# A change to a kernel

A Trainium2 kernel in Tile for eight cores. Each change is traced through the code before it is run; then its result is given, and at the end why.

## The inputs

From the reference program:

~~~python
kernel_name = 'mk_seq_postln_d1_jaxref_r4_756a73'
~~~

The reference program's inputs, by name, type and shape, before any split over the cores:

~~~text
L0_attn_batch: bfloat16 [16, 1024, 256]
L0_attn_W_qkv: bfloat16 [256, 768]
L0_attn_u_qkv: bfloat16 [768]
L0_attn_sigma_qkv: bfloat16 [1]
L0_attn_W_proj: bfloat16 [256, 256]
L0_attn_u_proj: bfloat16 [256]
L0_attn_sigma_proj: bfloat16 [1]
L0_ffn_weight_fp8: bfloat16 [256, 256]
L0_ffn_bias: bfloat16 [256]
L0_ffn_input_scale: bfloat16 [1]
L0_ffn_weight_scale: bfloat16 [1]
~~~

## The kernel

This version passes the check below.

~~~python
import numpy as np
import concourse.bass as bass
from concourse import mybir
from concourse.libnrt import PhysicalAddress, get_dma_mask_from_physical, logical_to_physical_core_id
F32 = mybir.dt.float32
BF16 = mybir.dt.bfloat16
I32 = mybir.dt.int32
ALU = mybir.AluOpType
ACTF = mybir.ActivationFunctionType
P = 128
D = 256
HEADS = 16
SEQ = 1024
NB = 2
NT = SEQ // P
EPS = 1e-5
CHUNKS = [(0, 0, 4), (0, 4, 4), (1, 0, 4), (1, 4, 3), (1, 7, 1)]
BANK = 512
def input_shard_spec():
    return {"L0_attn_batch": (("core_a", "core_b", "hbm"), None, None)}
def super_units(heads, qt0, nqt):
    units = []
    for i in range(0, len(heads), 2):
        pair = heads[i:i + 2]
        stream = []
        for h in pair:
            stream += [(h, kt, qt0 + j) for kt in range(qt0) for j in range(nqt)]
        rows = [[(h, qt0 + j, qt0 + q) for q in range(j, nqt)] for j in range(nqt) for h in pair]
        if nqt == 4:
            rows = rows[0:2] + [rows[2] + rows[6], rows[3] + rows[7], rows[4] + rows[5]]
        elif nqt == 3:
            rows = [rows[0] + rows[4], rows[1] + rows[5], rows[2] + rows[3]]
        for row in rows:
            stream += row
        assert len(stream) % 4 == 0
        for c in range(0, len(stream), 4):
            segs = []
            for h, kt, qt in stream[c:c + 4]:
                if segs and segs[-1][0] == h and segs[-1][1] == kt and segs[-1][2] + segs[-1][3] == qt:
                    segs[-1][3] += 1
                else:
                    segs.append([h, kt, qt, 1])
            units.append(segs)
    return units
def kernel(tc, ins, outs):
    nc = tc.nc
    x = ins["L0_attn_batch"]
    out = outs[0]
    par_np = np.zeros((P, 8), np.float32)
    for p in range(P):
        par_np[p, p // 16] = 1.0
    par_d = nc.inline_tensor(par_np, name="par_c")
    import contextlib
    with contextlib.ExitStack() as st:
        cpool = st.enter_context(tc.tile_pool(name="const", bufs=1))
        work = st.enter_context(tc.tile_pool(name="work", bufs=2))
        ppool = st.enter_context(tc.tile_pool(name="pp", bufs=6))
        spsum = st.enter_context(tc.tile_pool(name="spsum", bufs=1, space=bass.MemoryType.PSUM))
        mpsum = st.enter_context(tc.tile_pool(name="mpsum", bufs=3, space=bass.MemoryType.PSUM))
        xs = cpool.tile([P, NB * NT, D], BF16, name="xs")
        ident = cpool.tile([P, P], BF16, name="ident")
        par = cpool.tile([P, 8], F32, name="par")
        wqkv = cpool.tile([P, 2, 3 * D], BF16, name="wqkv")
        uq = cpool.tile([P, 3 * D], BF16, name="uq")
        wp = cpool.tile([P, 2, D], BF16, name="wp")
        up = cpool.tile([P, D], BF16, name="up")
        wf = cpool.tile([P, 2, D], BF16, name="wf")
        bias = cpool.tile([P, D], BF16, name="bias")
        scal = cpool.tile([P, 4], BF16, name="scal")
        xsrc = x.rearrange("b (t p) d -> p (b t) d", p=P)
        wsrc = ins["L0_attn_W_qkv"].rearrange("(c p) d -> p c d", p=P)
        nc.sync.dma_start(out=xs[:, 0:4, :], in_=xsrc[:, 0:4, :])
        nc.scalar.dma_start(out=uq[:], in_=ins["L0_attn_u_qkv"][:].partition_broadcast(P))
        nc.sync.dma_start(out=wqkv[:, 0, :], in_=wsrc[:, 0, :])
        nc.scalar.dma_start(out=wqkv[:, 1, :], in_=wsrc[:, 1, :])
        nc.sync.dma_start(out=par[:], in_=par_d[:, :])
        nc.sync.dma_start(out=scal[:, 0:1], in_=ins["L0_attn_sigma_qkv"][:].partition_broadcast(P))
        nc.gpsimd.memset(ident[:], 1.0)
        nc.gpsimd.affine_select(out=ident[:], in_=ident[:], pattern=[[1, P]], compare_op=ALU.is_equal, fill=0.0,
                                base=0, channel_multiplier=-1)
        warm = cpool.tile([P, 1], F32, name="warm")
        nc.vector.memset(warm[:], 0.0)
        nc.scalar.activation(warm[:], warm[:], ACTF.Exp)
        ones = cpool.tile([P, P], F32, name="ones")
        nc.vector.memset(ones[:], 1.0)
        nc.sync.dma_start(out=xs[:, 4:8, :], in_=xsrc[:, 4:8, :])
        nc.sync.dma_start(out=wp[:], in_=ins["L0_attn_W_proj"].rearrange("(c p) d -> p c d", p=P))
        nc.sync.dma_start(out=up[:], in_=ins["L0_attn_u_proj"][:].partition_broadcast(P))
        nc.sync.dma_start(out=scal[:, 1:2], in_=ins["L0_attn_sigma_proj"][:].partition_broadcast(P))
        nc.sync.dma_start(out=scal[:, 2:3], in_=ins["L0_ffn_input_scale"][:].partition_broadcast(P))
        nc.sync.dma_start(out=scal[:, 3:4], in_=ins["L0_ffn_weight_scale"][:].partition_broadcast(P))
        nc.sync.dma_start(out=wf[:], in_=ins["L0_ffn_weight_fp8"].rearrange("(c p) d -> p c d", p=P))
        nc.sync.dma_start(out=bias[:], in_=ins["L0_ffn_bias"][:].partition_broadcast(P))
        nc.sync.dma_start(out=xs[:, 8:16, :], in_=xsrc[:, 8:16, :])
        half = cpool.tile([P, 4], F32, name="half")
        nc.gpsimd.memset(half[:], 0.5)
        mhalf = cpool.tile([P, 4], F32, name="mhalf")
        nc.gpsimd.memset(mhalf[:], -0.5)
        xT = cpool.tile([P, 2, NB * SEQ], BF16, name="xT")
        qT = cpool.tile([P, 2, NB * SEQ], BF16, name="qT")
        kT = [cpool.tile([P, 2, NB * SEQ], BF16, name=f"kT{i}") for i in range(8)]
        v17 = cpool.tile([P, NB * NT, HEADS, 17], BF16, name="v17")
        nc.gpsimd.memset(v17[:, :, :, 16:17], 1.0)
        osb = cpool.tile([P, NB * NT, D], BF16, name="osb")
        every = nc.dram_tensor("every", [P, 7, NB * NT, D], BF16)
        def sigma(w, u, ncols, nm, pool, tag, act):
            wu = cpool.tile([P, 2], F32, name=f"wu_{nm}")
            for c in range(2):
                junk = work.tile([P, 3 * D], BF16, tag="junk", name="junk")
                nc.vector.scalar_tensor_tensor(
                    out=junk[:, :ncols], in0=w[:, c, :], scalar=1.0, in1=u[:],
                    op0=ALU.mult, op1=ALU.mult, accum_out=wu[:, c:c + 1])
            wub = cpool.tile([P, 2], BF16, name=f"wub_{nm}")
            nc.vector.tensor_copy(wub[:], wu[:])
            yield 2, 1.0, True
            nch = ncols // P
            ps = pool.tile([P, 512], F32, tag=tag, name="sig_ps")
            for j in range(nch):
                for c in range(2):
                    nc.tensor.matmul(ps[:, j:j + 1], lhsT=w[:, c, j * P:(j + 1) * P], rhs=wub[:, c:c + 1],
                                     start=(c == 0), stop=(c == 1))
            sq = cpool.tile([P, 2], F32, name=f"sq_{nm}")
            rsb = cpool.tile([P, 8], F32, name=f"rsb_{nm}")
            nc.vector.scalar_tensor_tensor(
                out=rsb[:, 6:8], in0=wub[:], scalar=1.0, in1=wub[:],
                op0=ALU.mult, op1=ALU.mult, accum_out=sq[:, 1:2])
            if act:
                nc.scalar.activation(rsb[:, :nch], ps[:, :nch], ACTF.Square, accum_out=sq[:, 0:1])
            else:
                nc.vector.tensor_copy(rsb[:, :nch], ps[:, :nch])
                nc.vector.scalar_tensor_tensor(
                    out=rsb[:, :nch], in0=rsb[:, :nch], scalar=1.0, in1=rsb[:, :nch],
                    op0=ALU.mult, op1=ALU.mult, accum_out=sq[:, 0:1])
            yield 1, 0.3, True
            tot = pool.tile([P, 512], F32, tag=tag, name="sig_tot")
            nc.tensor.matmul(tot[:, 0:2], lhsT=ones[:], rhs=sq[:], start=True, stop=True)
            r = cpool.tile([P, 1], F32, name=f"r_{nm}")
            nc.vector.reciprocal(r[:], tot[:, 0:1])
            ratio = cpool.tile([P, 1], F32, name=f"ratio_{nm}")
            nc.vector.tensor_tensor(ratio[:], tot[:, 1:2], r[:], op=ALU.mult)
            rat[nm] = ratio
            yield 1, 0.3
        rat = {}
        def k_mm(blk, g, pool, tag):
            tok = slice(blk * 512, (blk + 1) * 512)
            kp = pool.tile([P, 512], F32, tag=tag, name="k_ps")
            for h in range(2):
                nc.tensor.matmul(kp[:], lhsT=wqkv[:, h, D + g * P:D + (g + 1) * P], rhs=xT[:, h, tok],
                                 start=(h == 0), stop=(h == 1))
            kf = work.tile([P, 512], BF16, tag="kf", name="kf", bufs=3)
            return kp, kf
        def k_mask(blk, g, kf, which):
            tok = slice(blk * 512, (blk + 1) * 512)
            for a in which:
                nc.vector.tensor_scalar(kT[a][:, g, tok], kf[:], par[:, a:a + 1], None, op0=ALU.mult)
        def q_mm(blk, g, pool, tag):
            tok = slice(blk * 512, (blk + 1) * 512)
            qp = pool.tile([P, 512], F32, tag=tag, name="q_ps")
            for h in range(2):
                nc.tensor.matmul(qp[:], lhsT=wqkv[:, h, g * P:(g + 1) * P], rhs=xT[:, h, tok],
                                 start=(h == 0), stop=(h == 1))
            return qp
        def q_ev(blk, g, qp):
            tok = slice(blk * 512, (blk + 1) * 512)
            nc.vector.tensor_scalar(qT[:, g, tok], qp[:], qsc[:], None, op0=ALU.mult)
        def v_part(blk, tt, pool, tag, act):
            t0 = blk * 4
            vp = pool.tile([P, 2, D], F32, tag=tag, name="v_ps")
            for t in range(2):
                a = (t0 + tt * 2 + t) * P
                for h in range(2):
                    nc.tensor.matmul(vp[:, t, :], lhsT=xT[:, h, a:a + P], rhs=wqkv[:, h, 2 * D:3 * D],
                                     start=(h == 0), stop=(h == 1))
            o, i = (v17[:, t0 + tt * 2:t0 + tt * 2 + 2, :, 0:16], vp[:].rearrange("p t (h e) -> p t h e", h=HEADS))
            if act:
                nc.scalar.activation(o, i, ACTF.Copy)
            else:
                nc.vector.tensor_copy(o, i)
        def kq_gen(blk, g):
            kp, kf = k_mm(blk, g, mpsum, "m")
            nc.vector.tensor_copy(kf[:], kp[:])
            yield 1, 0.65
            for a in range(0, 8, 2):
                k_mask(blk, g, kf, (a, a + 1))
                yield 0, 0.5, a == 6
            q_ev(blk, g, q_mm(blk, g, mpsum, "m"))
            yield 1, 0.65, True
        def qkv_gen(blk):
            t0 = blk * 4
            tok = slice(blk * 512, (blk + 1) * 512)
            tp = mpsum.tile([P, 2, 512], BF16, tag="m", name="xt_ps")
            for h in range(2):
                for t in range(4):
                    nc.tensor.transpose(tp[:, h, t * P:(t + 1) * P], xs[:, t0 + t, h * P:(h + 1) * P], ident[:])
            for h in range(2):
                nc.vector.tensor_copy(xT[:, h, tok], tp[:, h, :])
            yield 2, 1.2, True
            for g in range(2):
                yield from kq_gen(blk, g)
            for tt in range(2):
                v_part(blk, tt, mpsum, "m", False)
                yield 1, 0.6, True
        M_ALL = {mybir.EngineType.PE, mybir.EngineType.Activation, mybir.EngineType.DVE}
        order = st.enter_context(tc.manual_schedule(engines=M_ALL))
        xt_a = spsum.tile([P, 3, 512], F32, tag="s0", name="xt_a")
        xt_b = spsum.tile([P, 2, 512], F32, tag="s1", name="xt_b")
        for h, tpp in enumerate((xt_a, xt_b)):
            tv = tpp[:, 0, :].bitcast(BF16)
            for t in range(4):
                nc.tensor.transpose(tv[:, t * P:(t + 1) * P], xs[:, t, h * P:(h + 1) * P], ident[:])
            if h == 0:
                nc.vector.tensor_copy(xT[:, h, 0:512], tv[:, 0:512])
            else:
                nc.scalar.activation(xT[:, h, 0:512], tv[:, 0:512], ACTF.Copy)
        sg = sigma(wqkv, uq, 3 * D, "qkv", mpsum, "m", True)
        kp0, kf0 = k_mm(0, 0, mpsum, "m")
        nc.scalar.activation(kf0[:], kp0[:], ACTF.Copy)
        next(sg)
        qp0 = xt_a[:, 1, :]
        for h in range(2):
            nc.tensor.matmul(qp0, lhsT=wqkv[:, h, 0:P], rhs=xT[:, h, 0:512], start=(h == 0), stop=(h == 1))
        next(sg)
        v_part(0, 0, mpsum, "m", True)
        v_part(0, 1, mpsum, "m", True)
        k_mask(0, 0, kf0, (0, 1, 2, 3, 4))
        next(sg)
        sig2 = cpool.tile([P, 1], F32, name="sig2")
        qsc = cpool.tile([P, 1], F32, name="qsc")
        nc.gpsimd.tensor_tensor(sig2[:], scal[:, 0:1], scal[:, 0:1], op=ALU.mult)
        nc.vector.scalar_tensor_tensor(out=qsc[:], in0=rat["qkv"][:], scalar=0.25, in1=sig2[:], op0=ALU.mult, op1=ALU.mult)
        nc.vector.tensor_scalar(qT[:, 0, 0:256], qp0[:, 0:256], qsc[:], None, op0=ALU.mult)
        nc.scalar.activation(qT[:, 0, 256:512], qp0[:, 256:512], ACTF.Copy, scale=qsc[:])
        k_mask(0, 0, kf0, (5, 6, 7))
        def rest0():
            yield from kq_gen(0, 1)
        s12 = cpool.tile([P, 1], F32, name="s12")
        sc_f = cpool.tile([P, 4], F32, name="sc_f")
        inv_is = cpool.tile([P, 1], F32, name="inv_is")
        eps2 = cpool.tile([P, 1], F32, name="eps2")
        bias_z = cpool.tile([P, D], F32, name="bias_z")
        wfT = cpool.tile([P, 2, D], BF16, name="wfT")
        fsc = sc_f[:, 3:4]
        def prep():
            yield from sigma(wp, up, D, "proj", mpsum, "m", False)
            nc.vector.tensor_copy(sc_f[:], scal[:])
            r12 = cpool.tile([P, 1], F32, name="r12")
            root = cpool.tile([P, 1], F32, name="root12")
            nc.vector.tensor_tensor(r12[:], rat["qkv"][:], rat["proj"][:], op=ALU.mult)
            nc.gpsimd.tensor_tensor(root[:], r12[:], half[:, 0:1], op=ALU.pow)
            yield 1, 0.2
            nc.vector.scalar_tensor_tensor(out=s12[:], in0=root[:], scalar=sc_f[:, 0:1], in1=sc_f[:, 1:2], op0=ALU.mult, op1=ALU.mult)
            ais = cpool.tile([P, 1], F32, name="ais")
            nc.vector.scalar_tensor_tensor(out=ais[:], in0=sc_f[:, 2:3], scalar=-1.0, in1=sc_f[:, 2:3], op0=ALU.mult, op1=ALU.max)
            nc.vector.reciprocal(inv_is[:], ais[:])
            nc.vector.scalar_tensor_tensor(out=eps2[:], in0=inv_is[:], scalar=EPS, in1=inv_is[:], op0=ALU.mult, op1=ALU.mult)
            nc.vector.tensor_scalar(bias_z[:], bias[:], inv_is[:], None, op0=ALU.mult)
            yield 0, 0.6, True
            wft_ps = mpsum.tile([P, 2, D], BF16, tag="m", name="wft_ps")
            for i in range(2):
                for o in range(2):
                    nc.tensor.transpose(wft_ps[:, i, o * P:(o + 1) * P], wf[:, o, i * P:(i + 1) * P], ident[:])
            nc.vector.tensor_copy(wfT[:], wft_ps[:])
            yield 1, 0.4
        class Chunk:
            pass
        def make_chunk(ci, b, qt0, nqt):
            ch = Chunk()
            ch.ci, ch.b, ch.qt0, ch.nqt = ci, b, qt0, nqt
            ch.attn = work.tile([P, 4, D], BF16, tag="attn", name="attn")
            hgs = [(0, 0), (0, 1), (1, 0), (1, 1)]
            per = max(1, min(4, 512 // (nqt * 4 * 17)))
            ch.supers = [hgs[i:i + per] for i in range(0, 4, per)]
            ch.units = []
            ch.avt = {}
            ch.left = {}
            for si, sup in enumerate(ch.supers):
                heads = [(g, a) for (g, sh) in sup for a in range(4 * sh, 4 * sh + 4)]
                us = super_units(heads, qt0, nqt)
                ch.units += [(si, u) for u in us]
                ch.left[si] = len(us)
            return ch
        class Grp:
            pass
        def emit_qk(G):
            ch = G.ch
            G.s_ps = spsum.tile([P, G.cap, 512], F32, tag="s%d" % (3 - G.cap), name="s_ps")
            for i, (si, segs) in enumerate(G.us):
                c0 = 0
                for ((g, a), kt, qlo, nq) in segs:
                    ktok = ch.b * SEQ + kt * P
                    qtok = ch.b * SEQ + qlo * P
                    nc.tensor.matmul(G.s_ps[:, i, c0:c0 + nq * P], lhsT=kT[a][:, g, ktok:ktok + P],
                                     rhs=qT[:, g, qtok:qtok + nq * P], start=True, stop=True)
                    c0 += nq * P
        def emit_exp(G):
            n = len(G.us)
            p_sb = ppool.tile([P, 3, 512], BF16, tag="p", name="p_sb")
            G.p_sb = p_sb
            nc.scalar.activation(p_sb[:, 0:n, :], G.s_ps[:, 0:n, :], ACTF.Exp)
            pos = []
            for i, (si, segs) in enumerate(G.us):
                c0 = 4 * i
                for (h, kt, qlo, nq) in segs:
                    if kt == qlo:
                        pos.append(c0)
                    c0 += nq
            pv = p_sb[:].rearrange("p c (j w) -> p (c j) w", w=P)
            while pos:
                n = 1
                if len(pos) > 1:
                    d = pos[1] - pos[0]
                    while n < len(pos) and pos[n] - pos[n - 1] == d:
                        n += 1
                v = pv[:, pos[0]:pos[n - 1] + 1:d, :] if n > 1 else pv[:, pos[0]:pos[0] + 1, :]
                nc.gpsimd.affine_select(out=v, in_=v, pattern=[[0, n], [1, P]],
                                        compare_op=ALU.is_ge, fill=0.0, base=0, channel_multiplier=-1)
                pos = pos[n:]
        def emit_av(G):
            ch = G.ch
            nqt, qt0, b = ch.nqt, ch.qt0, ch.b
            attn_v = ch.attn[:].rearrange("p t (g s x e) -> p t g s x e", g=2, s=2, x=4)
            done = 0.0
            for i, (si, segs) in enumerate(G.us):
                first = si not in ch.avt
                if first:
                    ch.avt[si] = mpsum.tile([P, nqt, len(ch.supers[si]), 4, 17], F32, tag="m", name="av_ps")
                av = ch.avt[si]
                ch.left[si] -= 1
                c0 = 0
                for bi, ((g, a), kt, qlo, nq) in enumerate(segs):
                    gi = ch.supers[si].index((g, a // 4))
                    for j in range(nq):
                        last = ch.left[si] == 0 and bi == len(segs) - 1 and j == nq - 1
                        nc.tensor.matmul(
                            av[:, qlo + j - qt0, gi, a % 4, :], lhsT=G.p_sb[:, i, c0:c0 + P],
                            rhs=v17[:, b * NT + kt, 8 * g + a, :],
                            start=first, stop=last, skip_group_check=True)
                        first = False
                        c0 += P
                if ch.left[si] == 0:
                    ng = len(ch.supers[si])
                    rec = work.tile([P, 64], F32, tag="rec", name="rec", bufs=4)
                    rv = rec[:, :nqt * ng * 4].rearrange("p (t g r) -> p t g r", t=nqt, g=ng)
                    for gj, (gg, ss) in enumerate(ch.supers[si]):
                        nc.vector.reciprocal(rv[:, :, gj, :], av[:, :, gj, :, 16])
                        nc.vector.tensor_tensor(
                            attn_v[:, 0:nqt, gg, ss, :, :], av[:, :, gj, :, 0:16],
                            rv[:, :, gj, :].unsqueeze(3).to_broadcast([P, nqt, 4, 16]), op=ALU.mult)
                        done += 0.2 + 0.09 * nqt
            return done
        def post(ci, b, qt0, nqt, attn):
            t0 = b * NT + qt0
            aT_ps = mpsum.tile([P, 2, 512], BF16, tag="m", name="aT_ps")
            for h in range(2):
                for t in range(nqt):
                    nc.tensor.transpose(aT_ps[:, h, t * P:(t + 1) * P], attn[:, t, h * P:(h + 1) * P], ident[:])
            aT = work.tile([P, 2, 512], BF16, tag="aT", name="aT")
            nc.vector.tensor_copy(aT[:, :, :nqt * P], aT_ps[:, :, :nqt * P])
            yield 2, 0.28 * nqt, True
            y = work.tile([P, 4, D], F32, tag="y", name="y")
            mv = work.tile([P, 4, 2], F32, tag="mv", name="mv")
            rstd = work.tile([P, 4], F32, tag="rstd", name="rstd")
            x1 = work.tile([P, 4, D], F32, tag="x1", name="x1")
            def norm_stats(src, eps, extra):
                bss = []
                for t in range(nqt):
                    bs = work.tile([P, 6], F32, tag="bs", name="bs", bufs=6)
                    nc.vector.bn_stats(out=bs[:], in_=src[:, t, :])
                    bss.append(bs)
                    if t < nqt - 1:
                        yield 0, 0.4
                for t in range(nqt):
                    nc.vector.bn_aggr(out=mv[:, t, :], in_=bss[t][:])
                nc.vector.tensor_scalar(rstd[:, :nqt], mv[:, :nqt, 1], eps, None, op0=ALU.add)
                nc.gpsimd.tensor_tensor(rstd[:, :nqt], rstd[:, :nqt], mhalf[:, :nqt], op=ALU.pow)
                yield 2, 0.6
                if extra:
                    nc.vector.tensor_scalar(rstd[:, :nqt], rstd[:, :nqt], inv_is[:], None, op0=ALU.mult)
            for tt in range(0, nqt, 2):
                n = min(2, nqt - tt)
                pj = mpsum.tile([P, 2, D], F32, tag="m", name="pj")
                for t in range(n):
                    for h in range(2):
                        nc.tensor.matmul(pj[:, t, :], lhsT=aT[:, h, (tt + t) * P:(tt + t + 1) * P], rhs=wp[:, h, :],
                                         start=(h == 0), stop=(h == 1))
                nc.vector.scalar_tensor_tensor(
                    out=y[:, tt:tt + n, :], in0=pj[:, :n, :], scalar=s12[:], in1=xs[:, t0 + tt:t0 + tt + n, :],
                    op0=ALU.mult, op1=ALU.add)
                yield 1, 0.33 * n, tt + 2 < nqt
            yield from norm_stats(y, EPS, True)
            xq = work.tile([P, 4, D], BF16, tag="xq", name="xq")
            pairs = [slice(t, min(t + 2, nqt)) for t in range(0, nqt, 2)]
            mags = [work.tile([P, 2, D], F32, tag="mag", name="mag") for _ in pairs]
            rqs = [work.tile([P, 2, D], F32, tag="rq", name="rq") for _ in pairs]
            for t in range(nqt):
                nc.vector.tensor_scalar(x1[:, t, :], y[:, t, :], mv[:, t, 0:1], rstd[:, t:t + 1],
                                        op0=ALU.subtract, op1=ALU.mult)
                if t % 2 == 1:
                    yield 0, 0.5
            for ts, mag in zip(pairs, mags):
                nn = ts.stop - ts.start
                nc.vector.tensor_scalar(mag[:, :nn, :].bitcast(I32), x1[:, ts, :].bitcast(I32), 0x7F800000, 0x00400000,
                                        op0=ALU.bitwise_and, op1=ALU.bitwise_or)
            yield 0, 0.7
            for ts, mag in zip(pairs, mags):
                nn = ts.stop - ts.start
                nc.vector.tensor_scalar(mag[:, :nn, :], mag[:, :nn, :], float(2 ** 20), 1.5 * 2 ** 14,
                                        op0=ALU.mult, op1=ALU.max)
            yield 0, 0.7
            for ts, mag, rq in zip(pairs, mags, rqs):
                nn = ts.stop - ts.start
                nc.vector.tensor_tensor(rq[:, :nn, :], x1[:, ts, :], mag[:, :nn, :], op=ALU.add)
                yield 0, 0.33 * nn
            for i, (ts, mag, rq) in enumerate(zip(pairs, mags, rqs)):
                nn = ts.stop - ts.start
                nc.vector.tensor_tensor(xq[:, ts, :], rq[:, :nn, :], mag[:, :nn, :], op=ALU.subtract)
                yield (2, 0.33 * nn, True) if i == len(pairs) - 1 else (0, 0.33 * nn)
            qT_ps = mpsum.tile([P, 2, 512], BF16, tag="m", name="qT_ps")
            for h in range(2):
                for t in range(nqt):
                    nc.tensor.transpose(qT_ps[:, h, t * P:(t + 1) * P], xq[:, t, h * P:(h + 1) * P], ident[:])
            xqT = work.tile([P, 2, 512], BF16, tag="xqT", name="xqT")
            nc.vector.tensor_scalar(xqT[:, :, :nqt * P], qT_ps[:, :, :nqt * P], 448.0, -448.0, op0=ALU.min, op1=ALU.max)
            for t in range(nqt):
                nc.gpsimd.tensor_tensor(x1[:, t, :], x1[:, t, :], bias_z[:], op=ALU.add)
            yield 2, 0.28 * nqt, True
            for tt in range(0, nqt, 2):
                n = min(2, nqt - tt)
                fp = mpsum.tile([P, 2, D], F32, tag="m", name="fp")
                for t in range(n):
                    for h in range(2):
                        nc.tensor.matmul(fp[:, t, :], lhsT=xqT[:, h, (tt + t) * P:(tt + t + 1) * P], rhs=wfT[:, h, :],
                                         start=(h == 0), stop=(h == 1))
                nc.vector.scalar_tensor_tensor(
                    out=y[:, tt:tt + n, :], in0=fp[:, :n, :], scalar=fsc, in1=x1[:, tt:tt + n, :],
                    op0=ALU.mult, op1=ALU.add)
                yield 1, 0.33 * n, tt + 2 < nqt
            yield from norm_stats(y, eps2[:], False)
            for t in range(nqt):
                nc.vector.tensor_scalar(osb[:, t0 + t, :], y[:, t, :], mv[:, t, 0:1], rstd[:, t:t + 1],
                                        op0=ALU.subtract, op1=ALU.mult)
            exchange(ci, b, qt0, nqt)
        outv = out.rearrange("(r b) (t p) d -> r b p t d", r=8, p=P)
        with tc.collective(replica_groups=[list(range(8))], shared_outs=[every[:]], sems=len(CHUNKS)) as cc:
            def exchange(ci, b, qt0, nqt):
                t0 = b * NT + qt0
                sl = slice(t0, t0 + nqt)
                for arm in tc.SwitchCoreId([mybir.EngineType.Pool, mybir.EngineType.SP], n=128):
                    rank = arm.logical % 8
                    base = arm.logical - rank
                    root = PhysicalAddress.from_phys(logical_to_physical_core_id(base, arm.node_id_4), node_id=arm.node_id_4)
                    if rank:
                        cc.remote_dma(every[:, rank - 1, sl, :], osb[:, sl, :], remote_sem=cc.sems[ci], pid=root.pnc,
                                      routing_id=root.rid, dma_engine_mask=get_dma_mask_from_physical(arm.pa.phys, root.phys))
                    else:
                        cc.wait_entry_barrier(synchronizes=[every[:]])
                        total = sum(bin(get_dma_mask_from_physical(
                            logical_to_physical_core_id(base + r, arm.node_id_4), root.phys)).count("1") for r in range(1, 8))
                        cc.wait_inc(cc.sems[ci], total, acquire=[every[:, :, sl, :]])
                        nc.sync.dma_start(out=outv[0, b, :, qt0:qt0 + nqt, :], in_=osb[:, sl, :])
                        for r in range(1, 8):
                            nc.sync.dma_start(out=outv[r, b, :, qt0:qt0 + nqt, :], in_=every[:, r - 1, sl, :])
            chunks = {}
            fill = []
            names = {}
            now = [0]
            def add(name, gen, pe=True):
                ent = [gen, now[0], name, pe]
                fill.append(ent)
                names[name] = ent
            budget = [0.0]
            pes = [0]
            def step(ent):
                try:
                    y_ = next(ent[0])
                    ent[1] = now[0] + y_[0]
                    ent[3] = len(y_) > 2 and y_[2]
                    budget[0] -= y_[1]
                    return True
                except StopIteration:
                    fill.remove(ent)
                    names.pop(ent[2], None)
                    return False
            def run_fill(width):
                budget[0] = min(budget[0] + width * 0.00075, 1.3)
                pes[0] = 1
                while budget[0] > 0:
                    for ent in list(fill):
                        if ent[1] <= now[0] and (pes[0] or not ent[3]):
                            pes[0] -= 1 if ent[3] else 0
                            step(ent)
                            break
                    else:
                        return
            def drain(name):
                while name in names:
                    step(names[name])
            seq = []
            for ci, (b, qt0, nqt) in enumerate(CHUNKS):
                chunks[ci] = ch = make_chunk(ci, b, qt0, nqt)
                for u in ch.units:
                    if seq and seq[-1].ch is ch and len(seq[-1].us) < seq[-1].cap:
                        seq[-1].us.append(u)
                    else:
                        G = Grp()
                        G.ch, G.us, G.cap = ch, [u], 2 if len(seq) % 2 else 3
                        seq.append(G)
            need = {1: "qkv1", 2: "qkv2", 3: "qkv3"}
            def qk(i):
                if i >= len(seq):
                    return
                G = seq[i]
                if G is not seq[0] and G.ch is not seq[i - 1].ch and G.ch.ci in need:
                    drain(need[G.ch.ci])
                if G.ch.ci == 0 and any(u[0] > 1 for u in G.us):
                    drain("rest0")
                emit_qk(G)
            add("rest0", rest0())
            add("qkv1", qkv_gen(1))
            add("prep", prep(), False)
            add("qkv2", qkv_gen(2))
            add("qkv3", qkv_gen(3))
            LAG = 2
            av_done = [0]
            def av_step(j):
                budget[0] -= emit_av(seq[j])
                pch = seq[j].ch
                if j + 1 < len(seq) and seq[j + 1].ch is not pch:
                    add(f"post{pch.ci}", post(pch.ci, pch.b, pch.qt0, pch.nqt, pch.attn))
                    fill.insert(sum(e[2].startswith("post") for e in fill[:-1]), fill.pop())
            qk(0)
            qk(1)
            for i, G in enumerate(seq):
                now[0] = i
                emit_exp(G)
                if i == 0:
                    run_fill(1536)
                qk(i + 2)
                if i % 2 and i > LAG:
                    av_step(i - LAG - 1)
                    av_step(i - LAG)
                    av_done[0] = i - LAG + 1
                run_fill(len(G.us) * 512)
            for j in range(av_done[0], len(seq)):
                av_step(j)
            while fill:
                step(fill[0])
            ch = seq[-1].ch
            for _ in post(ch.ci, ch.b, ch.qt0, ch.nqt, ch.attn):
                pass
~~~

## The check

Each version is built for the chip and then run in the instruction-level simulator with its race detector on. The run must end, and the outputs must be finite and agree with the reference within bounds. A version can fail by a data race, a semaphore race, a deadlock, NaN or inf, wrong values, a read of memory that it has not written, or a refusal by the build. The simulator fills memory that was never written with NaN and refuses most reads of bytes that still belong to an earlier tile. Tile gives a tile its slot at its first write; tiles of one tag take their slots in the order in which the code first writes them, while other ready work may be reordered; a deadlock over slots is found when the kernel is built.

## Change 1, to the kernel above

~~~diff
--- before.py
+++ after.py
@@ -14,24 +14,21 @@
 NB = 2
 NT = SEQ // P
 EPS = 1e-5
-CHUNKS = [(0, 0, 4), (0, 4, 4), (1, 0, 4), (1, 4, 3), (1, 7, 1)]
+CHUNKS = [(0, 0, 4), (0, 4, 4), (1, 0, 4), (1, 4, 2), (1, 6, 1), (1, 7, 1)]
+CAPS = (2, 2, 1)
 BANK = 512
 def input_shard_spec():
     return {"L0_attn_batch": (("core_a", "core_b", "hbm"), None, None)}
 def super_units(heads, qt0, nqt):
     units = []
-    for i in range(0, len(heads), 2):
-        pair = heads[i:i + 2]
-        stream = []
-        for h in pair:
-            stream += [(h, kt, qt0 + j) for kt in range(qt0) for j in range(nqt)]
-        rows = [[(h, qt0 + j, qt0 + q) for q in range(j, nqt)] for j in range(nqt) for h in pair]
+    m = 2 if nqt == 4 else 4
+    for i in range(0, len(heads), m):
+        some = heads[i:i + m]
+        full = [(h, kt, qt0 + j) for h in some for kt in range(qt0) for j in range(nqt)]
+        rows = [[(h, qt0 + j, qt0 + q) for q in range(j, nqt)] for j in range(nqt) for h in some]
         if nqt == 4:
             rows = rows[0:2] + [rows[2] + rows[6], rows[3] + rows[7], rows[4] + rows[5]]
-        elif nqt == 3:
-            rows = [rows[0] + rows[4], rows[1] + rows[5], rows[2] + rows[3]]
-        for row in rows:
-            stream += row
+        stream = [blk for row in rows for blk in row] + full
         assert len(stream) % 4 == 0
         for c in range(0, len(stream), 4):
             segs = []
@@ -54,7 +51,7 @@
     with contextlib.ExitStack() as st:
         cpool = st.enter_context(tc.tile_pool(name="const", bufs=1))
         work = st.enter_context(tc.tile_pool(name="work", bufs=2))
-        ppool = st.enter_context(tc.tile_pool(name="pp", bufs=6))
+        ppool = st.enter_context(tc.tile_pool(name="pp", bufs=9))
         spsum = st.enter_context(tc.tile_pool(name="spsum", bufs=1, space=bass.MemoryType.PSUM))
         mpsum = st.enter_context(tc.tile_pool(name="mpsum", bufs=3, space=bass.MemoryType.PSUM))
         xs = cpool.tile([P, NB * NT, D], BF16, name="xs")
@@ -202,7 +199,7 @@
                 yield 1, 0.6, True
         M_ALL = {mybir.EngineType.PE, mybir.EngineType.Activation, mybir.EngineType.DVE}
         order = st.enter_context(tc.manual_schedule(engines=M_ALL))
-        xt_a = spsum.tile([P, 3, 512], F32, tag="s0", name="xt_a")
+        xt_a = spsum.tile([P, 2, 512], F32, tag="s0", name="xt_a")
         xt_b = spsum.tile([P, 2, 512], F32, tag="s1", name="xt_b")
         for h, tpp in enumerate((xt_a, xt_b)):
             tv = tpp[:, 0, :].bitcast(BF16)
@@ -237,6 +234,7 @@
         sc_f = cpool.tile([P, 4], F32, name="sc_f")
         inv_is = cpool.tile([P, 1], F32, name="inv_is")
         eps2 = cpool.tile([P, 1], F32, name="eps2")
+        is2 = cpool.tile([P, 1], F32, name="is2")
         bias_z = cpool.tile([P, D], F32, name="bias_z")
         wfT = cpool.tile([P, 2, D], BF16, name="wfT")
         fsc = sc_f[:, 3:4]
@@ -252,6 +250,7 @@
             ais = cpool.tile([P, 1], F32, name="ais")
             nc.vector.scalar_tensor_tensor(out=ais[:], in0=sc_f[:, 2:3], scalar=-1.0, in1=sc_f[:, 2:3], op0=ALU.mult, op1=ALU.max)
             nc.vector.reciprocal(inv_is[:], ais[:])
+            nc.vector.tensor_tensor(is2[:], ais[:], ais[:], op=ALU.mult)
             nc.vector.scalar_tensor_tensor(out=eps2[:], in0=inv_is[:], scalar=EPS, in1=inv_is[:], op0=ALU.mult, op1=ALU.mult)
             nc.vector.tensor_scalar(bias_z[:], bias[:], inv_is[:], None, op0=ALU.mult)
             yield 0, 0.6, True
@@ -268,7 +267,7 @@
             ch.ci, ch.b, ch.qt0, ch.nqt = ci, b, qt0, nqt
             ch.attn = work.tile([P, 4, D], BF16, tag="attn", name="attn")
             hgs = [(0, 0), (0, 1), (1, 0), (1, 1)]
-            per = max(1, min(4, 512 // (nqt * 4 * 17)))
+            per = {1: 4, 2: 2, 3: 2, 4: 1}[nqt]
             ch.supers = [hgs[i:i + per] for i in range(0, 4, per)]
             ch.units = []
             ch.avt = {}
@@ -283,7 +282,7 @@
             pass
         def emit_qk(G):
             ch = G.ch
-            G.s_ps = spsum.tile([P, G.cap, 512], F32, tag="s%d" % (3 - G.cap), name="s_ps")
+            G.s_ps = spsum.tile([P, G.cap, 512], F32, tag="s%d" % G.slot, name="s_ps")
             for i, (si, segs) in enumerate(G.us):
                 c0 = 0
                 for ((g, a), kt, qlo, nq) in segs:
@@ -294,7 +293,7 @@
                     c0 += nq * P
         def emit_exp(G):
             n = len(G.us)
-            p_sb = ppool.tile([P, 3, 512], BF16, tag="p", name="p_sb")
+            p_sb = ppool.tile([P, 2, 512], BF16, tag="p", name="p_sb")
             G.p_sb = p_sb
             nc.scalar.activation(p_sb[:, 0:n, :], G.s_ps[:, 0:n, :], ACTF.Exp)
             pos = []
@@ -361,7 +360,8 @@
             mv = work.tile([P, 4, 2], F32, tag="mv", name="mv")
             rstd = work.tile([P, 4], F32, tag="rstd", name="rstd")
             x1 = work.tile([P, 4, D], F32, tag="x1", name="x1")
-            def norm_stats(src, eps, extra):
+            x1b = work.tile([P, 4, D], F32, tag="x1b", name="x1b")
+            def norm_stats(src, extra):
                 bss = []
                 for t in range(nqt):
                     bs = work.tile([P, 6], F32, tag="bs", name="bs", bufs=6)
@@ -371,11 +371,12 @@
                         yield 0, 0.4
                 for t in range(nqt):
                     nc.vector.bn_aggr(out=mv[:, t, :], in_=bss[t][:])
-                nc.vector.tensor_scalar(rstd[:, :nqt], mv[:, :nqt, 1], eps, None, op0=ALU.add)
+                if extra:
+                    nc.vector.tensor_scalar(rstd[:, :nqt], mv[:, :nqt, 1], EPS, is2[:], op0=ALU.add, op1=ALU.mult)
+                else:
+                    nc.vector.tensor_scalar(rstd[:, :nqt], mv[:, :nqt, 1], eps2[:], None, op0=ALU.add)
                 nc.gpsimd.tensor_tensor(rstd[:, :nqt], rstd[:, :nqt], mhalf[:, :nqt], op=ALU.pow)
                 yield 2, 0.6
-                if extra:
-                    nc.vector.tensor_scalar(rstd[:, :nqt], rstd[:, :nqt], inv_is[:], None, op0=ALU.mult)
             for tt in range(0, nqt, 2):
                 n = min(2, nqt - tt)
                 pj = mpsum.tile([P, 2, D], F32, tag="m", name="pj")
@@ -387,7 +388,7 @@
                     out=y[:, tt:tt + n, :], in0=pj[:, :n, :], scalar=s12[:], in1=xs[:, t0 + tt:t0 + tt + n, :],
                     op0=ALU.mult, op1=ALU.add)
                 yield 1, 0.33 * n, tt + 2 < nqt
-            yield from norm_stats(y, EPS, True)
+            yield from norm_stats(y, True)
             xq = work.tile([P, 4, D], BF16, tag="xq", name="xq")
             pairs = [slice(t, min(t + 2, nqt)) for t in range(0, nqt, 2)]
             mags = [work.tile([P, 2, D], F32, tag="mag", name="mag") for _ in pairs]
@@ -422,7 +423,7 @@
             xqT = work.tile([P, 2, 512], BF16, tag="xqT", name="xqT")
             nc.vector.tensor_scalar(xqT[:, :, :nqt * P], qT_ps[:, :, :nqt * P], 448.0, -448.0, op0=ALU.min, op1=ALU.max)
             for t in range(nqt):
-                nc.gpsimd.tensor_tensor(x1[:, t, :], x1[:, t, :], bias_z[:], op=ALU.add)
+                nc.gpsimd.tensor_tensor(x1b[:, t, :], x1[:, t, :], bias_z[:], op=ALU.add)
             yield 2, 0.28 * nqt, True
             for tt in range(0, nqt, 2):
                 n = min(2, nqt - tt)
@@ -432,10 +433,10 @@
                         nc.tensor.matmul(fp[:, t, :], lhsT=xqT[:, h, (tt + t) * P:(tt + t + 1) * P], rhs=wfT[:, h, :],
                                          start=(h == 0), stop=(h == 1))
                 nc.vector.scalar_tensor_tensor(
-                    out=y[:, tt:tt + n, :], in0=fp[:, :n, :], scalar=fsc, in1=x1[:, tt:tt + n, :],
+                    out=y[:, tt:tt + n, :], in0=fp[:, :n, :], scalar=fsc, in1=x1b[:, tt:tt + n, :],
                     op0=ALU.mult, op1=ALU.add)
                 yield 1, 0.33 * n, tt + 2 < nqt
-            yield from norm_stats(y, eps2[:], False)
+            yield from norm_stats(y, False)
             for t in range(nqt):
                 nc.vector.tensor_scalar(osb[:, t0 + t, :], y[:, t, :], mv[:, t, 0:1], rstd[:, t:t + 1],
                                         op0=ALU.subtract, op1=ALU.mult)
@@ -458,8 +459,9 @@
                             logical_to_physical_core_id(base + r, arm.node_id_4), root.phys)).count("1") for r in range(1, 8))
                         cc.wait_inc(cc.sems[ci], total, acquire=[every[:, :, sl, :]])
                         nc.sync.dma_start(out=outv[0, b, :, qt0:qt0 + nqt, :], in_=osb[:, sl, :])
-                        for r in range(1, 8):
-                            nc.sync.dma_start(out=outv[r, b, :, qt0:qt0 + nqt, :], in_=every[:, r - 1, sl, :])
+                        for t in range(nqt):
+                            nc.sync.dma_start(out=outv[1:8, b, :, qt0 + t, :],
+                                              in_=every[:, :, t0 + t, :].rearrange("p r d -> r p d"))
             chunks = {}
             fill = []
             names = {}
@@ -473,7 +475,7 @@
             def step(ent):
                 try:
                     y_ = next(ent[0])
-                    ent[1] = now[0] + y_[0]
+                    ent[1] = now[0] + 2.5 * y_[0]
                     ent[3] = len(y_) > 2 and y_[2]
                     budget[0] -= y_[1]
                     return True
@@ -482,11 +484,11 @@
                     names.pop(ent[2], None)
                     return False
             def run_fill(width):
-                budget[0] = min(budget[0] + width * 0.00075, 1.3)
-                pes[0] = 1
+                budget[0] = min(budget[0] + width * 0.00075, 1.0)
+                pes[0] = min(pes[0] + width / 1280, 1)
                 while budget[0] > 0:
                     for ent in list(fill):
-                        if ent[1] <= now[0] and (pes[0] or not ent[3]):
+                        if ent[1] <= now[0] and (pes[0] >= 1 or not ent[3]):
                             pes[0] -= 1 if ent[3] else 0
                             step(ent)
                             break
@@ -503,7 +505,8 @@
                         seq[-1].us.append(u)
                     else:
                         G = Grp()
-                        G.ch, G.us, G.cap = ch, [u], 2 if len(seq) % 2 else 3
+                        G.ch, G.us, G.slot = ch, [u], len(seq) % len(CAPS)
+                        G.cap = CAPS[G.slot]
                         seq.append(G)
             need = {1: "qkv1", 2: "qkv2", 3: "qkv3"}
             def qk(i):
@@ -520,31 +523,26 @@
             add("prep", prep(), False)
             add("qkv2", qkv_gen(2))
             add("qkv3", qkv_gen(3))
-            LAG = 2
-            av_done = [0]
+            AHEAD, LAG = 3, 2
             def av_step(j):
                 budget[0] -= emit_av(seq[j])
                 pch = seq[j].ch
                 if j + 1 < len(seq) and seq[j + 1].ch is not pch:
                     add(f"post{pch.ci}", post(pch.ci, pch.b, pch.qt0, pch.nqt, pch.attn))
                     fill.insert(sum(e[2].startswith("post") for e in fill[:-1]), fill.pop())
-            qk(0)
-            qk(1)
+            for i in range(AHEAD):
+                qk(i)
             for i, G in enumerate(seq):
-                now[0] = i
+                now[0] += len(G.us)
                 emit_exp(G)
-                if i == 0:
-                    run_fill(1536)
-                qk(i + 2)
-                if i % 2 and i > LAG:
-                    av_step(i - LAG - 1)
+                qk(i + AHEAD)
+                if i >= LAG:
                     av_step(i - LAG)
-                    av_done[0] = i - LAG + 1
                 run_fill(len(G.us) * 512)
-            for j in range(av_done[0], len(seq)):
+            for j in range(len(seq) - LAG, len(seq)):
                 av_step(j)
+            ch = seq[-1].ch
+            add("last", post(ch.ci, ch.b, ch.qt0, ch.nqt, ch.attn))
             while fill:
-                step(fill[0])
-            ch = seq[-1].ch
-            for _ in post(ch.ci, ch.b, ch.qt0, ch.nqt, ch.attn):
-                pass
+                for ent in list(fill):
+                    step(ent)
~~~

### Trace

1. Hunks in order.
 - `CHUNKS` gets six entries, so `sems=len(CHUNKS)` gives 6. `CAPS` is new.
 - `super_units` groups 2 or 4 heads and puts diagonal rows before full blocks.
 - `pp` has 9 buffers of [P,2,512]. `xt_a` shrinks to 2 banks.
 - `is2`, `x1b` and a new `per` table are added. Tag `s%d` now follows `G.slot`.
 - `norm_stats` folds `is2` into the variance.
 - The seven output DMAs become one per t.
 - `step` multiplies delays by 2.5. `run_fill` accumulates `pes` fractionally and caps the budget at 1.0.
 - The main loop uses `AHEAD, LAG = 3, 2`, counts `now` in units, and ends in a round-robin over `fill`.

2. PSUM banks: s0 has 2, s1 has 2, s2 has 1 and tag m has 3, total 8. The Trainium skill's PSUM page gives 8 banks per partition, so this fits exactly. `qp0 = xt_a[:, 1, :]` is still inside two banks.

3. Do the unit streams divide by 4?
 - nqt=4: 2 heads × 10 = 20 diagonal blocks.
 - nqt=2: 4 × 3 = 12, plus full 4·4·2 = 32.
 - nqt=1: 4 diagonals plus 4·6 or 4·7.
 - All are multiples of 4. An av tile at nqt=2, per=2 holds 2·2·4·17 = 272 fp32; at nqt=1, per=4 it also holds 272. Both are under 512.

4. Is the algebra of `is2` right? (var+EPS)·is² raised to −0.5 is rstd/|is|, which is what the removed multiply by `inv_is` gave. `is2` is a [P,1] fp32 SBUF scalar beside an immediate, which is legal. Its writer sits in `prep`, in the same step as `s12`, `inv_is`, `eps2` and `bias_z`.

5. That makes the emission order of `prep` against `post0` decisive: is `s12` written before `scalar=s12[:]` is emitted? Nothing calls `drain("prep")`; only `rest0` and the `need` entries qkv1..3 are drained. `post0` is also inserted at the front of `fill`, so it outranks `prep`. The order rests on budget arithmetic alone, which this diff changes.

6. Chunk 0 has 4 supers of 10 units, 40 units, in groups of 2,2,1: 24 groups (0..23). Per call the budget gains 0.768 or 0.384, and `pes` gains 0.8 or 0.4.
 - i=0: now 2, pes 0.8. rest0 and qkv1 need PE. prep was added with False, so its step 1 runs: ready at 7, flag PE, budget −0.232.
 - i=1: now 4, pes 1. rest0's k step, pes 0.
 - i=3, 4: rest0's four masks.
 - i=5: now 10. rest0's q step, pes 0, flagged True, ready 12.5.
 - i=7: now 14, pes 1. rest0's final `next` ends it, but `pes[0] -= 1` is charged first, leaving 0.
 - i=9: now 17. qkv1 transposes, ready 22.
 - i=11: now 20, pes 1, budget 0.95. qkv1 is not ready, so prep step 2 runs, ready 22.5, PE flag again.

7. Continuing, with 0.56 charged when each super finishes:
 - i=13: now 24. qkv1 (ready 22) takes the token.
 - i=15, 16: its masks.
 - i=17: now 30. Its q step takes the token.
 - i=19: now 34. Its second k step takes the token, ready 36.5, budget −0.17.
 - i=20: budget 0.21, pes 0.4, prep blocked.
 - i=21: now 37. `qk(24)` is the first group of chunk 1, so `drain(need[...])` runs the rest of qkv1: 2.0 + 0.65 + 1.2 = 3.85. Budget is −3.64, then −2.87.
 - i=22..24: −2.10, −1.72, −0.95. No fill step runs.

8. i=25: now 44. `av_step(23)` closes chunk 0, charges 0.56 and adds `post0` at the front. Budget −0.74. At i=26 it is −0.36.
 - i=27: now 47, budget 0.41, pes 1. `post0` goes first: the aT transposes, cost 1.12, ready 47+5 = 52, PE flag, pes 0.
 - i=28: now 49, pes 0.8. prep is blocked.
 - i=29: now 50, pes 1, budget 0.44. post0 is not ready; prep step 3 (`sig_tot`, `rat["proj"]`) runs, ready 52.5, no PE flag.
 - i=30: now 52, pes 0.8. post0 is ready but lacks a token; prep waits for 52.5.
 - i=31: now 54, budget 1.0, pes 1. Both are ready. `for ent in list(fill)` meets post0 first, so the pj step is emitted.

9. That step emits `scalar=s12[:]`. The only write, `nc.vector.scalar_tensor_tensor(out=s12[:], ...)`, is in prep's fifth `next`, and prep has made three. Program order thus holds a VectorE read of `s12` with no earlier writer. Tile derives dependencies from earlier accesses, so none can make this read wait for a later write, and `s12` has no slot yet. The margin was checked: prep's fourth step becomes ready at 52.5, the call at 52 misses it by half a unit, and even then a fifth step 2.5 units later would follow post0's.

10. Remaining places, briefly.
 - Can `y` (bufs 2) jam with three posts open? Chunks 3, 4 and 5 have 44, 28 and 32 units against roughly 36 to 50 per four-tile post, oldest first; overlap stays near two, by estimate.
 - The output DMA reads `every[:, :, t0+t, :]`, inside the acquired `every[:, :, sl, :]`; both sides are (7, 128, 256).
 - `x1b` is written by GpSimd before the fp step reads it, in SBUF.

11. Ranking: the read of `s12` before any write is fixed by Python arithmetic, hence certain on every schedule. The expected failure is a read of memory never written, reported either while Tile traces it or by the simulator. NaN would be only its consequence.

Verdict before the run: it reads memory that it has not written, or goes out of bounds (chance of passing: 6 in 100).

### Result

The version read memory that it had not written, or went out of bounds.

~~~text
concourse.bass_interp.WorkerFailure: Worker process crashed during simulation: 1 (exit code 1), 2 (exit code 1), 3 (exit code 1), 4 (exit code 1), 5 (exit code 1), 6 (exit code 1), 7 (exit code 1), 8 (exit code 1)
Worker 1 raised RuntimeError: Attempt to read data for sbuf tensor s12_235 (id: 43) accessed memory that's uninitialized
(The other workers' errors are in this exception's `raised`, and on stderr.)
~~~

## Trying a fix

Steps 5 and 9 found this fault: the message's `s12`, uninitialized on all eight workers, is the tile `post0` reads before `prep` writes it. A repair must finish `prep` before any post can be stepped; `av_step`, where every interleaved post is added, is the place.

~~~diff
--- before.py
+++ after.py
@@ -529,4 +529,5 @@
                 pch = seq[j].ch
                 if j + 1 < len(seq) and seq[j + 1].ch is not pch:
+                    drain("prep")
                     add(f"post{pch.ci}", post(pch.ci, pch.b, pch.qt0, pch.nqt, pch.attn))
                     fill.insert(sum(e[2].startswith("post") for e in fill[:-1]), fill.pop())
~~~

The drain emits the writes of `s12`, `is2`, `eps2`, `bias_z` and `wfT` before `post0` exists, so no post can precede them. Its PSUM tiles are each consumed within a step, so three `m` buffers suffice. It charges about 1.5 budget and shifts later fill steps; a third open post could then jam `y` or `mag` in the closing round-robin. By estimate only two overlap. Later faults hidden by the first read remain a modest risk. Chance of passing: 84 in 100.

The patched version passed the check.

The run confirms that draining `prep` removes the uninitialized read and that no other failure shows; the patched version was not run on a chip. The patch cures the fault and gives up only the spreading of `prep`'s last steps among chunk 1's groups. A drain in `qk` before chunk 1 would also do. "must finish `prep` before any post can be stepped" is too strict: the first step of a post reads nothing that `prep` writes, and it is enough that each write in `prep` is emitted before the read that needs it. "where every interleaved post is added" is false: `add("last", ...)` stands outside `av_step`, and the closing loop can interleave it, by then behind the drain.

## Why change 1 failed

The deciding rule is how Tile tracks accesses, and the message shows what follows from it here: between accesses to one tile, a dependency that Tile derives can only point back to an earlier access, so a generator's write must be emitted before another's read. In the kernel before the change no drain forced that order either; its faster pacing alone protected the read.

A chip would be harmed: DVE is in `M_ALL` and its reader is emitted first, so it would scale the projection by whatever the SBUF held (not run).

The trace in hindsight. The forecast was right. Step 5 decided it, by asking whether anything drains `prep` before `post0` reads its result; steps 6 to 9 settled it. The result settles step 11's open point, "either while Tile traces it or by the simulator": the build finished and the simulator raised it. Step 10's "roughly 36 to 50" units per post was an estimate; the patched version, with the same post code and pool sizes, shows no jam.

To carry over. When a change alters the pacing of a filler queue that emits work in Python, replay the queue for each value that one entry writes and another reads. Look for a drain that forces the writer's emission first.
